# A change to a kernel

A Trainium2 kernel in Tile for eight cores. Each change is traced through the code before it is run; then its result is given, and at the end why.

## The inputs

From the reference program:

~~~python
kernel_name = 'mk_xattn_ffn_d1_seqx_r4_c04711'
~~~

The reference program's inputs, by name, type and shape, before any split over the cores:

~~~text
x: bfloat16 [4, 512, 256]
ctx_1024: bfloat16 [4, 512, 256]
L0_xattn_Wq: bfloat16 [256, 256]
L0_xattn_bq: bfloat16 [256]
L0_xattn_Wk: bfloat16 [256, 256]
L0_xattn_bk: bfloat16 [256]
L0_xattn_Wv: bfloat16 [256, 256]
L0_xattn_bv: bfloat16 [256]
L0_xattn_Wo: bfloat16 [256, 256]
L0_xattn_bo: bfloat16 [256]
L0_ffn_w1: bfloat16 [1024, 256]
L0_ffn_b1: bfloat16 [1024]
L0_ffn_w2: bfloat16 [256, 1024]
L0_ffn_b2: bfloat16 [256]
~~~

## The kernel

This version passes the check below.

~~~python
import numpy as np
import concourse.bass as bass
import concourse.tile as tile
from concourse import mybir
from concourse.libnrt import (
    PhysicalAddress,
    get_dma_mask_from_physical,
    logical_to_physical_core_id,
)
from concourse.kernels.custom_comms.operand import DstId, remote_transfer
BF = mybir.dt.bfloat16
FP16 = mybir.dt.float16
F32 = mybir.dt.float32
ALU = mybir.AluOpType
ACT = mybir.ActivationFunctionType
AX = mybir.AxisListType
ENG = mybir.EngineType
ALL8 = ("core_a", "core_b", "hbm")
L = 512
MAGIC = 1536.0
def input_shard_spec():
    batch = (("core_a", "core_b"), None, None)
    return {
        "x": batch,
        "ctx_1024": batch,
        "L0_xattn_Wq": ("hbm", None),
        "L0_xattn_bq": ("hbm",),
        "L0_xattn_Wk": ("hbm", None),
        "L0_xattn_bk": ("hbm",),
        "L0_xattn_Wv": ("hbm", None),
        "L0_xattn_bv": ("hbm",),
        "L0_ffn_w1": (ALL8, None),
        "L0_ffn_w2": (None, ALL8),
    }
def _tables():
    p = np.arange(128)
    m = np.arange(128)
    fwd = np.zeros((128, 2, 2, 2, 128))
    for tt in range(2):
        t = (2 * p + tt)[:, None]
        for par in range(2):
            ang = 2 * np.pi * (((2 * m + par)[None, :] * t) % L) / L
            fwd[:, tt, par, 0] = np.cos(ang)
            fwd[:, tt, par, 1] = np.sin(ang)
        fwd[:, tt, 0, 1, 0] = (-1.0) ** t[:, 0]
    fwd /= 16.0
    inv = np.zeros((128, 2, 3, 256))
    tau = np.arange(256)[None, :]
    for par in range(2):
        ang = 2 * np.pi * (((2 * m + par)[:, None] * tau) % L) / L
        inv[:, 0, par] = 2 * np.cos(ang)
        inv[:, 1, par] = 2 * np.sin(ang)
    inv[0, 0, 0] = 1.0
    inv[0, 1, 0] = (-1.0) ** tau[0]
    inv[:, :, 2] = -inv[:, :, 1]
    ident = np.eye(128)
    head = (p[:, None] // 16 == np.arange(8)[None, :]).astype(float)
    ind = np.zeros((128, 4, 32))
    ind[:, 0] = np.concatenate([head, head, head, head], 1)
    ind[:, 1] = np.concatenate([head, -head, head, -head], 1)
    ind[:, 2:4] = -ind[:, 0:2]
    dm = np.zeros((128, 16))
    for h in range(8):
        dm[h, h] = dm[8 + h, h] = 0.5
        dm[h, 8 + h] = 0.5
        dm[8 + h, 8 + h] = -0.5
    row = np.zeros((128, 128))
    row[0, 0] = L / 16.0
    f16 = np.float16
    sel = np.zeros((128, 128))
    for h in range(8):
        sel[h, h::8] = 1.0
    e0 = np.zeros((128, 128))
    e0[0] = 1.0
    cst = np.concatenate([ident, np.zeros((128, 128)), ind.reshape(128, 128), dm, row, sel, e0], 1).astype(f16)
    cst[:, 128:256] = (np.eye(128).astype(np.uint16) * 0x3F80).view(f16)
    return fwd.reshape(128, 1024).astype(f16), inv.reshape(128, 1536).astype(f16), cst
def kernel(tc, ins, outs):
    nc = tc.nc
    with (
        tc.sbuf_pool(name="sb", bufs=1) as sb,
        tc.psum_pool(name="psA", bufs=2) as psA,
        tc.psum_pool(name="psB", bufs=3) as psB,
        tc.psum_pool(name="psC", bufs=2) as psC,
        tc.psum_pool(name="psF", bufs=1) as psF,
        tc.manual_schedule(engines={ENG.PE, ENG.DVE, ENG.Activation, ENG.Pool}),
    ):
        _body(tc, nc, ins, outs, sb, psA, psB, psC, psF)
def _body(tc, nc, ins, outs, sb, psA, psB, psC, psF):
    out = outs[0]
    fwd_np, inv_np, cst_np = _tables()
    fwd_d = nc.inline_tensor(fwd_np, name="dft_fwd")
    inv_d = nc.inline_tensor(inv_np, name="dft_inv")
    cst_d = nc.inline_tensor(cst_np, name="consts")
    NC = cst_np.shape[1]
    x_d, ctx_d = ins["x"], ins["ctx_1024"]
    V, S, G, T = nc.vector, nc.scalar, nc.gpsimd, nc.tensor
    def row(ap):
        return ap.unsqueeze(0)
    def t(shape, dt, name):
        return sb.tile(shape, dt, name=name)
    def pa(shape, dt, name):
        return psA.tile(shape, dt, name=name, tag="A")
    def pb(shape, dt, name):
        return psB.tile(shape, dt, name=name, tag="B")
    def pcc(shape, dt, name):
        return psC.tile(shape, dt, name=name, tag="C")
    x_sb = t([128, 4, 256], BF, "x_sb")
    c_sb = t([128, 4, 256], BF, "c_sb")
    fwd = t([128, 2, 2, 2, 128], FP16, "fwd")
    inv = t([128, 2, 3, 256], FP16, "inv")
    cst = t([128, NC], FP16, "cst")
    wkq = t([128, 2, 256], BF, "wkq")
    wv = t([128, 256], BF, "wv")
    wo = t([128, 2, 256], BF, "wo")
    w12 = t([128, 2, 256], BF, "w12")
    bqk = t([128, 3, 128], BF, "bqk")
    b2 = t([128, 256], BF, "b2")
    bo = t([128, 256], BF, "bo")
    b1 = t([128, 1024], BF, "b1")
    xo = t([128, 2, 256], BF, "xo")
    def half(ap, h):
        return ap[0, h * 256 : (h + 1) * 256, :].rearrange("(p t) d -> p (t d)", t=2)
    def hv(tl, h):
        return tl[:, 2 * h : 2 * h + 2, :].rearrange("p t d -> p (t d)")
    dma = nc.sync.dma_start
    dma(hv(x_sb, 0), half(x_d, 0))
    dma(hv(x_sb, 1), half(x_d, 1))
    dma(
        c_sb[:].rearrange("p (h t) d -> p h (t d)", h=2),
        ctx_d[0, :, :].rearrange("(h p t) d -> p h (t d)", h=2, t=2),
    )
    dma(fwd[:].rearrange("p a b c d -> p (a b c d)"), fwd_d[:, :])
    dma(w12[:, 0], ins["L0_ffn_w1"][:, :])
    dma(w12[:, 1].rearrange("p (t f) -> p t f", t=2), ins["L0_ffn_w2"][:, :].rearrange("(t p) f -> p t f", p=128))
    dma(cst[:], cst_d[:, :])
    dma(wkq[:, 0], ins["L0_xattn_Wk"][:, :])
    dma(wkq[:, 1], ins["L0_xattn_Wq"][:, :])
    dma(wv[:], ins["L0_xattn_Wv"][:, :].rearrange("(h k) d -> k h d", k=16))
    dma(wo[:], ins["L0_xattn_Wo"][:, :].rearrange("(t p) c -> p t c", p=128))
    dma(bqk[:, 1, :], row(ins["L0_xattn_bk"][:]).broadcast_to([128, 128]))
    dma(bqk[:, 0, :], row(ins["L0_xattn_bq"][:]).broadcast_to([128, 128]))
    dma(bqk[:, 2, :], row(ins["L0_xattn_bv"][:]).broadcast_to([128, 128]))
    dma(inv[:].rearrange("p a b c -> p (a b c)"), inv_d[:, :])
    pid = nc.sync.partition_id()
    dma(xo[:], x_d[0, bass.ds((pid % 2) * 256, 256), :].rearrange("(t p) d -> p t d", p=128))
    dma(bo[:], row(ins["L0_xattn_bo"][:]).broadcast_to([128, 256]))
    dma(b1[:], row(ins["L0_ffn_b1"][:]).broadcast_to([128, 1024]))
    id16 = cst[:, 0:128]
    ident = cst[:, 128:256].bitcast(BF)
    ind = cst[:, 256:384].rearrange("p (a b) -> p a b", a=4)
    dmask = cst[0:16, 384:400]
    dc0 = cst[:, 400:528]
    sel = cst[0:16, 528:656]
    ones0 = cst[:, 656:784]
    zf = t([128, 512], BF, "zf")
    V.memset(zf[:], 0.0)
    eps = t([128, 1], F32, "eps")
    V.memset(eps[:], 1e-5)
    warm = t([128, 1], F32, "warm")
    S.preload_act_table_set("natural_log_exp_and_others")
    ones_f = t([128, 128], F32, "ones_f")
    G.memset(ones_f[:], 1.0 / (1024 * 256))
    mcol = t([128, 1], BF, "mcol")
    G.memset(mcol[:], -1.0 / 256)
    self_ = t([16, 128], F32, "self")
    mhalf = t([128, 1], F32, "mhalf")
    G.memset(mhalf[:], -0.5)
    half_ = t([128, 1], F32, "half")
    G.memset(half_[:], 0.5)
    pf = psF.tile([128, 512], F32, name="pf")
    def fill(n, cols=512):
        for _ in range(n):
            T.matmul(pf[:, 0:cols], lhsT=zf[:, 0:128], rhs=zf[:, 0:cols], start=True, stop=True)
    absall = t([128, 8, 2], F32, "absall")
    wall = [t([128, 8, 256], BF, f"wall{k}") for k in range(2)]
    oall = t([128, 2, 2, 128], FP16, "oall")
    yall = t([128, 2, 8, 256], BF, "yall")
    cm = tc.collective(
        replica_groups=[list(range(8))],
        shared_outs=[absall[:], wall[0][:], wall[1][:], oall[:], yall[:]],
        sems=12,
    )
    cc = cm.__enter__()
    s_abs, l_own, *rest = cc.sems
    s_w, s_pair, s_y = rest[0:2], rest[2:4], (rest[4:7], rest[7:10])
    groups = (((1, 2, 3), (4, 5), (6, 7)), ((1,), (2, 3, 4, 5), (6, 7)))
    st = t([128, 4, 6], F32, "st")
    mv = t([128, 4, 2], F32, "mv")
    lnv = t([128, 4], F32, "lnv")
    rstd = t([128, 4], F32, "rstd")
    V.bn_stats(st[:, 0, :], x_sb[:, 0, :])
    V.bn_stats(st[:, 1, :], x_sb[:, 1, :])
    V.bn_aggr(mv[:, 0, :], st[:, 0, :])
    V.bn_aggr(mv[:, 1, :], st[:, 1, :])
    V.bn_stats(st[:, 2, :], x_sb[:, 2, :])
    V.bn_stats(st[:, 3, :], x_sb[:, 3, :])
    V.bn_aggr(mv[:, 2, :], st[:, 2, :])
    V.bn_aggr(mv[:, 3, :], st[:, 3, :])
    for hh in range(2):
        r = slice(2 * hh, 2 * hh + 2)
        S.activation(lnv[:, r], mv[:, r, 1], ACT.Ln, bias=eps[:])
        S.activation(rstd[:, r], lnv[:, r], ACT.Exp, scale=-0.5)
    ce = t([128, 2, 256], FP16, "ce")
    cd = t([128, 2, 256], FP16, "cd")
    G.tensor_tensor(ce[:], c_sb[:, 0:2, :], c_sb[:, 2:4, :], ALU.add)
    G.tensor_tensor(cd[:, 1], c_sb[:, 1, :], c_sb[:, 3, :], ALU.subtract)
    G.dma_start(out=b2[:], in_=row(ins["L0_ffn_b2"][:]).broadcast_to([128, 256]))
    xn = t([128, 4, 256], FP16, "xn")
    for i in range(4):
        if i == 2:
            V.tensor_tensor(cd[:, 0], c_sb[:, 0, :], c_sb[:, 2, :], ALU.subtract)
        V.tensor_scalar(xn[:, i, :], x_sb[:, i, :], mv[:, i, 0:1], rstd[:, i : i + 1], ALU.subtract, ALU.mult)
    xe = t([128, 2, 256], FP16, "xe")
    xd = t([128, 2, 256], FP16, "xd")
    V.tensor_tensor(xe[:], xn[:, 0:2, :], xn[:, 2:4, :], ALU.add)
    V.tensor_tensor(xd[:], xn[:, 0:2, :], xn[:, 2:4, :], ALU.subtract)
    part = t([128, 2], F32, "part")
    junk = t([128, 256], BF, "junk")
    S.activation(junk[:], w12[:, 0], ACT.Abs, accum_out=part[:, 0:1])
    S.activation(junk[:], w12[:, 1], ACT.Abs, accum_out=part[:, 1:2])
    inc = cc.remote_dma_broadcast_einops(absall[:], part[:], remote_sem=s_abs, repeat="R p f -> S p R f", local_sem=l_own)
    def dft_part(pp, par, src):
        for dt_ in range(2):
            for tt in range(2):
                T.matmul(
                    pp[dt_][:, :, par, :],
                    lhsT=src[:, tt, dt_ * 128 : (dt_ + 1) * 128],
                    rhs=fwd[:, tt, par, :, :],
                    start=tt == 0,
                    stop=tt == 1,
                )
    wT = t([128, 3, 2, 128], BF, "wT")
    fill(10)
    cfp = [pb([128, 2, 2, 128], F32, f"cf_ps{d}") for d in range(2)]
    xfp = [[p([128, 2, 128], F32, f"xf_ps{cs}{d}") for d, p in enumerate(ps)] for cs, ps in enumerate(((pcc, pcc), (pb, pa)))]
    dft_part(cfp, 0, ce)
    dft_part(cfp, 1, cd)
    ps = pa([128, 3, 2, 128], BF, "ps_wT")
    for k in range(2):
        for d in range(2):
            T.transpose(ps[:, k, d, :], wkq[:, k, d * 128 : (d + 1) * 128], ident)
    def dft_x(par, src):
        for cs in range(2):
            for d in range(2):
                for tt in range(2):
                    T.matmul(
                        xfp[cs][d][:, par, :],
                        lhsT=src[:, tt, d * 128 : (d + 1) * 128],
                        rhs=fwd[:, tt, par, cs, :],
                        start=tt == 0,
                        stop=tt == 1,
                    )
    dft_x(0, xe)
    dft_x(1, xd)
    cf = t([128, 2, 2, 2, 128], FP16, "cf")
    S.copy(cf[:, 0], cfp[0][:])
    S.copy(wT[:, 0:2], ps[:, 0:2])
    V.tensor_copy(cf[:, 1], cfp[1][:])
    cc.wait_inc(s_abs, inc, acquire=[absall[:]])
    xf = t([128, 2, 2, 2, 128], FP16, "xf")
    tot = t([128, 2], F32, "tot")
    V.tensor_reduce(tot[:], absall[:].rearrange("p r k -> p k r"), AX.X, ALU.add)
    for cs in range(2):
        S.copy(xf[:, 0, cs], xfp[cs][0][:])
        V.tensor_copy(xf[:, 1, cs], xfp[cs][1][:])
    def proj(f, k, cs, p):
        for dt_ in range(2):
            T.matmul(
                p[:],
                lhsT=wT[:, k, dt_, :],
                rhs=f[:, dt_, cs],
                start=dt_ == 0,
                stop=dt_ == 1,
            )
            if dt_ == 0 and cs == 0:
                T.matmul(
                    p[:, 0, 0:1],
                    lhsT=bqk[:, 1 - k, :],
                    rhs=dc0[:, 0:1],
                    start=False,
                    stop=False,
                    skip_group_check=True,
                )
    wop = t([128, 2, 256], BF, "wop")
    for j in range(2):
        for ct in range(2):
            G.tensor_copy(
                wop[:, j, ct * 128 : (ct + 1) * 128].rearrange("p (k h) -> p k h", h=8),
                wo[:, j, ct * 128 : (ct + 1) * 128].rearrange("p (h k) -> p k h", k=16),
            )
    K = t([128, 2, 2, 128], FP16, "K")
    KX = t([128, 2, 128], FP16, "KX")
    G.memset(K[:, 1, 0, 0:1], 0.0)
    kf = [pb([128, 2, 128], F32, f"kf{cs}") for cs in range(2)]
    qf = [pcc([128, 2, 128], F32, f"qf{cs}") for cs in range(2)]
    def flat(ap):
        return ap.rearrange("p a b -> p (a b)")
    proj(cf, 0, 0, kf[0])
    proj(cf, 0, 1, kf[1])
    proj(xf, 1, 0, qf[0])
    for d in range(2):
        T.transpose(ps[:, 2, d, :], wv[:, d * 128 : (d + 1) * 128], ident)
    proj(xf, 1, 1, qf[1])
    pm = pa([128, 2], F32, "pm")
    T.matmul(pm[:], lhsT=ones_f[:], rhs=tot[:], start=True, stop=True)
    S.copy(K[:, 0], kf[0][:])
    S.copy(flat(K[:, 1])[:, 1:256], flat(kf[1][:])[:, 1:256])
    S.copy(KX[:, 0, 0:1], kf[1][:, 0, 0:1])
    S.copy(wT[:, 2], ps[:, 2])
    G.tensor_copy(flat(KX[:])[:, 1:256], flat(K[:, 0])[:, 1:256])
    qs = t([128, 2, 128], FP16, "qs")
    P1 = t([128, 2, 2, 128], FP16, "P1")
    P2 = t([128, 2, 2, 128], FP16, "P2")
    V.tensor_tensor(P1[:, 0], qf[0][:], K[:, 0], ALU.mult)
    S.copy(qs[:], qf[0][:])
    mw = t([128, 4], F32, "mw")
    V.tensor_scalar(mw[:, 0:2], pm[:], 1e-5, None, ALU.max)
    V.tensor_tensor(P1[:, 1], qf[1][:], K[:, 1], ALU.mult)
    V.tensor_tensor(P2[:, 1], qf[1][:], KX[:], ALU.mult)
    V.tensor_tensor(P2[:, 0], qs[:], K[:, 1], ALU.mult)
    vf = [pb([128, 2, 128], F32, f"vf{cs}") for cs in range(2)]
    for cs in range(2):
        for par in range(2):
            dc = cs == 0 and par == 0
            for dt_ in range(2):
                T.matmul(
                    vf[cs][:, par, :],
                    lhsT=cf[:, dt_, cs, par, :],
                    rhs=wT[:, 2, dt_, :],
                    start=dt_ == 0,
                    stop=dt_ == 1 and not dc,
                )
            if dc:
                T.matmul(
                    vf[cs][:, par, :],
                    lhsT=dc0,
                    rhs=bqk[:, 2, :].rearrange("p (h k) -> p k h", k=16),
                    start=False,
                    stop=True,
                )
    Vv = t([128, 2, 2, 128], FP16, "Vv")
    VX = t([128, 2, 128], FP16, "VX")
    S.copy(Vv[:, 0], vf[0][:])
    S.copy(flat(Vv[:, 1]), flat(vf[1][:]))
    S.copy(VX[:], vf[0][:])
    S.copy(VX[0:1, 0, :], vf[1][0:1, 0, :])
    S.copy(Vv[0:1, 1, 0, :], zf[0:1, 0:128])
    SC = 256.0 / (L * 16)
    gt = t([128, 2, 256], BF, "gt")
    lt = t([128, 2, 256], BF, "lt")
    qw = t([128, 2, 256], BF, "qw")
    def below(k):
        V.tensor_scalar(lt[:, k], w12[:, k], thr[:, 2 + k : 3 + k], None, ALU.is_lt)
    def above(k):
        V.tensor_scalar(gt[:, k], w12[:, k], thr[:, k : k + 1], None, ALU.is_gt)
    thr = t([128, 4], F32, "thr")
    G.tensor_scalar(thr[:, 0:2], mw[:, 0:2], 0.5, None, ALU.mult)
    G.tensor_scalar(thr[:, 2:4], mw[:, 0:2], -0.5, None, ALU.mult)
    G.tensor_scalar(lt[:, 1], w12[:, 1], thr[:, 3:4], None, ALU.is_lt)
    Psb = t([128, 2, 2, 32], FP16, "Psb")
    pP = [pa([128, 2, 32], F32, f"pP{cs}") for cs in range(2)]
    for cs, P in ((0, P1), (1, P2)):
        for par in range(2):
            for j in range(2) if cs == 0 else (1, 0):
                T.matmul(
                    pP[cs][:, par, :],
                    lhsT=P[:, j, par, :],
                    rhs=ind[:, par + (2 if cs and j == 0 else 0), :],
                    start=j == cs,
                    stop=j == 1 - cs,
                )
    corr = pa([32, 256], F32, "corr")
    order = [(0, 0), (0, 1), (1, 0), (1, 1)]
    V.tensor_scalar(Psb[:, 0], pP[0][:], SC, None, ALU.mult)
    V.tensor_scalar(Psb[:, 1], pP[1][:], SC, None, ALU.mult)
    below(0)
    above(0)
    idQ = t([128, 128], FP16, "idQ")
    V.tensor_scalar(idQ[:], id16, 127.0, None, ALU.mult)
    V.tensor_copy(self_[:], sel)
    G.tensor_tensor(qw[:, 0], gt[:, 0], lt[:, 0], ALU.subtract)
    G.tensor_scalar(gt[:, 1], w12[:, 1], thr[:, 1:2], None, ALU.is_gt)
    G.tensor_tensor(qw[:, 1], gt[:, 1], lt[:, 1], ALU.subtract)
    xb = t([128, 2, 256], F32, "xb")
    xm = t([128, 2], F32, "xm")
    xc0 = t([128, 2, 256], FP16, "xc0")
    for n, (cs, par) in enumerate(order):
        T.matmul(corr[:], lhsT=Psb[:, cs, par, :], rhs=inv[:, cs, par, :], start=n == 0, stop=n == 3)
    v16 = t([32, 16], F32, "v16")
    v8 = t([32, 8], F32, "v8")
    V.max(v16[:, 0:8], corr[:])
    swap = [(i ^ 8) for i in range(32)]
    nown = t([32, 1], F32, "nown")
    V.tensor_scalar(nown[:], v16[:, 0:1], -1.0, None, ALU.mult)
    V.stream_shuffle(v16[:, 8:16], v16[:, 0:8], swap)
    nb = t([32, 1], F32, "nb")
    V.tensor_reduce(nb[:], v16[:], AX.X, ALU.max, negate=True)
    V.max(v8[:], v16[:])
    pwo = pcc([128, 2, 256], BF, "pwo")
    pwm = pcc([128, 2], F32, "pwm")
    for ct in range(2):
        for j in range(2):
            T.transpose(pwo[:, ct, j * 128 : (j + 1) * 128], wop[:, j, ct * 128 : (ct + 1) * 128], ident)
    for ct in range(2):
        for j in range(2):
            T.matmul(pwm[:, ct : ct + 1], lhsT=wop[:, j, ct * 128 : (ct + 1) * 128], rhs=mcol[:], start=j == 0, stop=j == 1)
    fill(1)
    pw = [pb([128, 2, 128], BF, f"pw{k}") for k in range(2)]
    def turn_w(k):
        for d in range(2):
            T.transpose(pw[k][:, d, :], qw[:, k, d * 128 : (d + 1) * 128], ident)
    turn_w(0)
    fill(3)
    Ex = t([16, 256], FP16, "Ex")
    S.activation(Ex[:], corr[0:16, :], ACT.Exp, bias=nown[0:16, :])
    shift = t([16, 1], F32, "shift")
    S.activation(shift[:], v16[0:16, 0:1], ACT.Exp, bias=nb[0:16, :])
    dm = t([16, 16], FP16, "dm")
    S.activation(dm[:], dmask, ACT.Copy, scale=shift[:])
    qwT = t([128, 2, 256], BF, "qwT")
    S.copy(qwT[:, 0], pw[0][:].rearrange("p a b -> p (a b)"))
    inc = cc.remote_dma_broadcast_einops(
        wall[0][:], qwT[:, 0], remote_sem=s_w[0], repeat="R p f -> S p R f", local_sem=l_own
    )
    E6 = t([16, 6], F32, "E6")
    ssum = t([16, 1], F32, "ssum")
    S.activation(E6[:], v8[0:16, 0:6], ACT.Exp, bias=nb[0:16, :], accum_out=ssum[:])
    woT = t([128, 2, 256], BF, "woT")
    S.copy(woT[:], pwo[:])
    W = t([16, 256], FP16, "W")
    V.scalar_tensor_tensor(W[:], corr[0:16, :], v8[0:16, 5:6], Ex[:], ALU.is_ge, ALU.mult)
    def residual(i):
        V.scalar_tensor_tensor(xb[:, i], xo[:, i], 1.0, bo[:], ALU.mult, ALU.add, accum_out=xm[:, i : i + 1])
    residual(0)
    pW = pa([128, 2, 16], F32, "pW")
    for tt in range(2):
        T.matmul(pW[:, tt, :], lhsT=W[:].rearrange("h (p t) -> h t p", t=2)[:, tt, :], rhs=dm[:], start=True, stop=True)
    fill(1)
    WT = t([128, 2, 16], FP16, "WT")
    V.tensor_copy(WT[:], pW[:])
    residual(1)
    V.tensor_scalar(xm[:], xm[:], -1.0 / 256, None, ALU.mult)
    pF = pb([128, 2, 2, 8], F32, "pF")
    for cs in range(2):
        for par in range(2):
            for tt in range(2):
                T.matmul(
                    pF[:, cs, par, :],
                    lhsT=fwd[:, tt, par, cs, :],
                    rhs=WT[:, tt, par * 8 : par * 8 + 8],
                    start=tt == 0,
                    stop=tt == 1,
                )
    turn_w(1)
    S.copy(qwT[:, 1], pw[1][:].rearrange("p a b -> p (a b)"))
    woC = t([128, 2, 256], FP16, "woC")
    wom = t([128, 2], F32, "wom")
    S.copy(wom[:], pwm[:])
    for ct in range(2):
        S.activation(woC[:, ct], pwo[:, ct], ACT.Identity, bias=wom[:, ct : ct + 1])
    for i in range(2):
        S.activation(xc0[:, i], xb[:, i], ACT.Identity, bias=xm[:, i : i + 1])
    prs = pa([128, 1], F32, "prs")
    T.matmul(prs[:], lhsT=self_[:], rhs=ssum[:], start=True, stop=True)
    fill(3)
    Fs = t([128, 2, 2, 8], FP16, "Fs")
    V.tensor_copy(Fs[:], pF[:])
    PA = t([128, 2, 2, 128], FP16, "PA")
    PB = t([128, 2, 2, 128], FP16, "PB")
    RI = t([128, 2, 2, 128], FP16, "RI")
    def hk(ap):
        return ap.rearrange("p a (k h) -> p a k h", h=8)
    def bc(cs):
        return Fs[:, cs].unsqueeze(2).broadcast_to([128, 2, 16, 8])
    V.tensor_tensor(hk(PA[:, 0]), hk(Vv[:, 0]), bc(0), ALU.mult)
    V.tensor_tensor(hk(PB[:, 0]), hk(Vv[:, 1]), bc(1), ALU.mult)
    G.tensor_tensor(hk(PB[:, 1]), hk(VX[:]), bc(1), ALU.mult)
    cc.remote_dma_broadcast_einops(
        wall[1][:], qwT[:, 1], remote_sem=s_w[1], repeat="R p f -> S p R f", local_sem=l_own
    )
    rc = t([128, 1], F32, "rc")
    V.reciprocal(rc[:], prs[:])
    V.tensor_tensor(RI[:, 0], PA[:, 0], PB[:, 0], ALU.subtract)
    V.tensor_tensor(hk(PA[:, 1]), hk(Vv[:, 1]), bc(0), ALU.mult)
    V.tensor_tensor(RI[:, 1], PA[:, 1], PB[:, 1], ALU.add)
    woQ = t([128, 2, 256], FP16, "woQ")
    V.reciprocal(mw[:, 3:4], mw[:, 0:1])
    V.tensor_scalar(woQ[:], woC[:], 127.0, None, ALU.mult)
    V.tensor_scalar(mw[:, 2:3], mw[:, 3:4], ((1.0 + 1e-5) / 256) ** 0.5, None, ALU.mult)
    osb = t([128, 2, 2, 128], FP16, "osb")
    po = [[pool([128, 128], F32, f"po{i}{hf}") for hf, pool in enumerate((pcc, pb))] for i in range(2)]
    for cs in range(2):
        for i in range(2):
            for hf in range(2):
                for par in range(2):
                    T.matmul(
                        po[i][hf][:],
                        lhsT=RI[:, cs, par, :],
                        rhs=inv[:, cs, par + (hf if par else 0), i * 128 : (i + 1) * 128],
                        start=cs + par == 0,
                        stop=cs + par == 2,
                    )
    for i in range(2):
        V.tensor_scalar(osb[:, i, 0], po[i][0][:], rc[:], None, ALU.mult)
        S.activation(osb[:, i, 1], po[i][1][:], ACT.Copy, scale=rc[:])
        for arm in tc.SwitchCoreId([ENG.Pool], n=128):
            me = arm.logical % 8
            node = arm.node_id_4 & 1
            transfers = []
            taken = 0
            for hf in (0, 1):
                pd = logical_to_physical_core_id(arm.logical - me % 2 + hf, node, trn_type="TRN2")
                to = PhysicalAddress.from_phys(pd)
                free = get_dma_mask_from_physical(arm.pa.phys, pd) & ~taken
                eng = [e for e in range(16) if free >> e & 1][:8]
                mask = sum(1 << e for e in eng)
                taken |= mask
                assert len(eng) == 8
                transfers.append(
                    remote_transfer(
                        dst_ids=[DstId(rid=to.rid, pnc=to.pnc)],
                        dma_engine_mask=mask,
                        remote_sem=s_pair[i].sem,
                        src=osb[:, i, hf],
                        dst=oall[:, i, me % 2],
                    )
                )
            cc.remote_dma_fused(transfers, local_sem=l_own)
        cc.wait_inc(s_pair[i], 16, acquire=[oall[:, i]])
    cc.wait_inc(
        l_own,
        3 * G.remote_dma_broadcast_local_sem_inc + 32,
        acquire_for_writing=[part[:], qwT[:], osb[:]],
        block_collective=True,
    )
    for k in range(2):
        cc.wait_inc(s_w[k], inc, acquire=[wall[k][:]])
    S.preload_act_table_set("gelu_and_others")
    xc = [pcc([128, 257], F32, f"xc{i}") for i in range(2)]
    xs = [pb([128, 257], F32, f"xs{i}") for i in range(2)]
    xr = pb([128, 2, 256], F32, "xr")
    VS = ((1.0 + 1e-5) / 256) ** 0.5 / 127
    for i in range(2):
        V.memset(xs[i][:, 256:257], 1e-10)
        V.memset(xc[i][:, 256:257], 1e-5 / VS)
    def head(p, i, eye):
        T.matmul(p[:, 0:256], lhsT=eye, rhs=xc0[:, i, :], start=True, stop=False)
    def heads(p, i, w):
        for s in range(2):
            T.matmul(p[:, 0:256], lhsT=oall[:, i, s, :], rhs=w[:, s, :], start=False, stop=s == 1)
    for i in range(2):
        head(xs[i], i, id16)
        head(xc[i], i, idQ[:])
    for i in range(2):
        heads(xs[i], i, woC)
        heads(xc[i], i, woQ)
    def rows(i, parts):
        for k in parts:
            if k < 2:
                T.matmul(xr[:, i], lhsT=ones0, rhs=(bo, b2)[k][:], start=k == 0, stop=False)
            elif k == 2:
                T.matmul(xr[:, i], lhsT=ident, rhs=xo[:, i, :], start=False, stop=False)
            else:
                T.matmul(xr[:, i], lhsT=oall[:, i, k - 3, :], rhs=woT[:, k - 3, :], start=False, stop=k == 4)
    rows(0, range(5))
    xqT = t([128, 2, 2, 128], BF, "xqT")
    x1b = t([128, 2, 256], F32, "x1b")
    xsq = t([128, 257], BF, "xsq")
    mx = [t([128, 8], F32, f"mx_{i}") for i in range(2)]
    q16 = [t([128, 256], FP16, f"q16_{i}") for i in range(2)]
    dg = t([128, 128], BF, "dg")
    xq = t([128, 256], BF, "xq")
    def var(i):
        S.activation(xsq[:], xc[i][:], ACT.Square, scale=mw[:, 2:3], accum_out=mx[i][:, 1:2])
        G.tensor_tensor(mx[i][:, 3:4], mx[i][:, 1:2], half_[:], ALU.pow)
    def amax(i):
        V.tensor_reduce(mx[i][:, 4:5], xs[i][:], AX.X, ALU.max, apply_absolute_value=True)
    def inv_amax(i):
        V.reciprocal(mx[i][:, 5:6], mx[i][:, 4:5])
    def quant(i):
        V.tensor_scalar(q16[i][:], xc[i][:, 0:256], mx[i][:, 5:6], MAGIC, ALU.mult, ALU.add)
    def bias_scale(i):
        V.tensor_scalar(dg[:], ident, mx[i][:, 3:4], mx[i][:, 5:6], ALU.mult, ALU.mult)
    def inv_rms(i):
        V.reciprocal(mx[i][:, 7:8], mx[i][:, 3:4])
    def deq(i):
        V.tensor_tensor(mx[i][:, 6:7], mx[i][:, 4:5], mx[i][:, 7:8], ALU.mult)
    px = [pa([128, 2, 128], (FP16, BF)[i], f"px_{i}") for i in range(2)]
    def turn(i):
        for d in range(2):
            T.transpose(px[i][:, d, :], (q16[0], xq)[i][:, d * 128 : (d + 1) * 128], (id16, ident)[i])
    var(0)
    amax(0)
    inv_amax(0)
    quant(0)
    turn(0)
    bias_scale(0)
    var(1)
    S.activation(xqT[:, 0], px[0][:], ACT.Copy, bias=-MAGIC)
    S.copy(x1b[:, 0], xr[:, 0])
    inv_rms(0)
    amax(1)
    deq(0)
    inv_amax(1)
    inv_rms(1)
    quant(1)
    deq(1)
    V.tensor_scalar(xq[:], q16[1][:], -MAGIC, mx[1][:, 6:7], ALU.add, ALU.mult)
    ph = {}
    def bias1(i, n):
        ph[i, n] = (pb, pcc)[i]([128, 512], F32, f"ph_{i}{n}")
        T.matmul(ph[i, n][:], lhsT=(dg[:], ones0)[i], rhs=b1[:, n * 512 : (n + 1) * 512], start=True, stop=False)
    bias1(1, 0)
    bias1(0, 0)
    h = t([128, 2, 1026], BF, "h")
    am = t([128, 2, 8], F32, "am")
    sq = t([128, 1024], BF, "sq")
    hq = t([128, 2, 1024], FP16, "hq")
    hT = t([128, 2, 8, 128], BF, "hT")
    pt = {}
    def ffn1(i, n):
        for d in range(2):
            T.matmul(
                ph[i, n][:],
                lhsT=xqT[:, i, d, :],
                rhs=wall[0][:, 4 * n : 4 * n + 4, d * 128 : (d + 1) * 128],
                start=False,
                stop=d == 1,
            )
        S.activation(h[:, i, n * 512 : (n + 1) * 512], ph[i, n][:], ACT.Gelu, scale=1.0 if i else mx[i][:, 6:7])
    V.memset(h[:, :, 1024:1025], 1e-5 * 1e-5**0.5)
    def absmax(i, n):
        src = h[:, i, n * 512 : (n + 1) * 512 + (2 - i) * n]
        dst = am[:, i, n : n + 1] if n or i else h[:, i, 1025:1026]
        V.tensor_reduce(dst, src, AX.X, ALU.max, apply_absolute_value=True)
    def scale(i):
        if i:
            V.tensor_scalar(am[:, i, 3:4], am[:, i, 1:2], am[:, i, 0:1], 1.0 / 127.0, ALU.max, ALU.mult)
            y_scale(0)
        else:
            V.tensor_scalar(am[:, i, 3:4], am[:, i, 1:2], 1.0 / 127.0, None, ALU.mult)
        V.reciprocal(am[:, i, 4:5], am[:, i, 3:4])
        V.tensor_scalar(hq[:, i], h[:, i, 0:1024], am[:, i, 4:5], MAGIC, ALU.mult, ALU.add)
    pieces = (((0, 3), (3, 6), (6, 8)), ((0, 2), (2, 4), (4, 8)))
    def transposes(i):
        pt[i] = [p([128, b - a, 128], FP16, f"pt_{i}{a}") for (a, b), p in zip(pieces[i], (pa, pa, pcc))]
        for (a, b), p in zip(pieces[i], pt[i]):
            for f in range(a, b):
                T.transpose(p[:, f - a, :], hq[:, i, f * 128 : (f + 1) * 128], id16)
    def integers(i, k):
        a, b = pieces[i][k]
        S.activation(hT[:, i, a:b], pt[i][k][:], ACT.Copy, bias=-MAGIC)
    def ffn2(i, pools):
        py = [p([128, 256 // len(pools)], F32, f"py_{i}{c}") for c, p in enumerate(pools)]
        for fs in [range(*k) for k in pieces[i]]:
            for c, p in enumerate(py):
                n = 256 // len(pools)
                for f in fs:
                    T.matmul(
                        p[:],
                        lhsT=hT[:, i, f, :],
                        rhs=wall[1][:, f, c * n : (c + 1) * n],
                        start=f == 0,
                        stop=f == 7,
                    )
        return py
    def rms_a(i):
        S.activation(sq[:], h[:, i, 0:1024], ACT.Square, accum_out=am[:, i, 5:6])
    def rms_b(i):
        G.tensor_scalar(am[:, i, 5:6], am[:, i, 5:6], 1.0 / 1024.0, 1e-5, ALU.mult, ALU.add)
        G.tensor_tensor(am[:, i, 6:7], am[:, i, 5:6], mhalf[:], ALU.pow)
    def y_scale(i):
        V.scalar_tensor_tensor(am[:, i, 7:8], am[:, i, 6:7], am[:, i, 3:4], mw[:, 1:2], ALU.mult, ALU.mult)
    def result(i, py, c):
        n = py[c].shape[-1]
        k = slice(c * n, (c + 1) * n)
        V.scalar_tensor_tensor(yall[:, i, 0, k], py[c][:], am[:, i, 7:8], x1b[:, i, k], ALU.mult, ALU.add)
    ov = out[:, :, :].rearrange("b (s i p) d -> p i (b s) d", s=2, i=2)
    def send(i, c, pieces):
        k = slice(c * 256 // pieces, (c + 1) * 256 // pieces)
        for arm in tc.SwitchCoreId([ENG.Pool], n=256):
            me = arm.logical % 8
            node = arm.node_id_4 & 1
            phys = [logical_to_physical_core_id(arm.logical - me + r, node, trn_type="TRN2") for r in range(8)]
            to = PhysicalAddress.from_phys(phys[0])
            masks = [get_dma_mask_from_physical(q, phys[0]) for q in phys]
            for sem, g in zip(s_y[i], groups[i]):
                if me in g:
                    cc.remote_dma_fused(
                        [
                            remote_transfer(
                                dst_ids=[DstId(rid=to.rid, pnc=to.pnc)],
                                dma_engine_mask=masks[me],
                                remote_sem=sem.sem,
                                src=yall[:, i, 0, k],
                                dst=yall[:, i, me, k],
                            )
                        ],
                        local_sem=l_own,
                    )
                    if i and c:
                        n = (1 + pieces) * bin(masks[me]).count("1")
                        cc.wait_inc(l_own, n, acquire_for_writing=[yall[:, :, 0]], block_collective=True)
                if not me and c == pieces - 1:
                    n = pieces * sum(bin(masks[r]).count("1") for r in g)
                    cc.wait_inc(sem, n, acquire=[yall[:, i, g[0] : g[-1] + 1]])
    def store():
        for arm in tc.SwitchCoreId([ENG.SP], n=256):
            if arm.logical % 8:
                continue
            for i in range(2):
                for g in groups[i]:
                    r = slice(0 if g[0] == 1 else g[0], g[-1] + 1)
                    nc.sync.dma_start(ov[:, i, r], yall[:, i, r])
    ffn1(0, 0)
    bias1(0, 1)
    ffn1(0, 1)
    turn(1)
    absmax(0, 0)
    V.tensor_copy(xqT[:, 1], px[1][:])
    rms_a(0)
    rows(1, range(5))
    bias1(1, 1)
    ffn1(1, 0)
    ffn1(1, 1)
    absmax(0, 1)
    scale(0)
    rms_b(0)
    transposes(0)
    for k in range(3):
        integers(0, k)
    absmax(1, 0)
    absmax(1, 1)
    scale(1)
    py0 = ffn2(0, (pcc,))
    transposes(1)
    rms_a(1)
    integers(1, 0)
    integers(1, 1)
    S.copy(x1b[:, 1], xr[:, 1])
    result(0, py0, 0)
    V.tensor_scalar(hT[:, 1, 4:8], pt[1][2][:], -MAGIC, None, ALU.add)
    rms_b(1)
    send(0, 0, 1)
    py1 = ffn2(1, (pcc, pa))
    y_scale(1)
    V.tensor_copy(am[:, 1, 2:3], x1b[:, 1, 255:256])
    for c in range(2):
        result(1, py1, c)
        send(1, c, 2)
    store()
    cm.__exit__(None, None, None)
~~~

## The check

Each version is built for the chip and then run in the instruction-level simulator with its race detector on. The run must end, and the outputs must be finite and agree with the reference within bounds. A version can fail by a data race, a semaphore race, a deadlock, NaN or inf, wrong values, a read of memory that it has not written, or a refusal by the build. The simulator fills memory that was never written with NaN and refuses most reads of bytes that still belong to an earlier tile. Tile gives a tile its slot at its first write; tiles of one tag take their slots in the order in which the code first writes them, while other ready work may be reordered; a deadlock over slots is found when the kernel is built.

## Change 1, to the kernel above

~~~diff
--- before.py
+++ after.py
@@ -183,8 +183,8 @@
     )
     cc = cm.__enter__()
     s_abs, l_own, *rest = cc.sems
-    s_w, s_pair, s_y = rest[0:2], rest[2:4], (rest[4:7], rest[7:10])
-    groups = (((1, 2, 3), (4, 5), (6, 7)), ((1,), (2, 3, 4, 5), (6, 7)))
+    s_w, s_pair, s_y = rest[0:2], rest[2:4], (rest[4:6], rest[6:10])
+    groups = (((1, 2, 3), (4, 5, 6, 7)), ((1,), (2, 3), (4, 5), (6, 7)))
     st = t([128, 4, 6], F32, "st")
     mv = t([128, 4, 2], F32, "mv")
     lnv = t([128, 4], F32, "lnv")
~~~

### Trace

1. The diff has one hunk with two lines. The first re-cuts the list of collective semaphores: `s_y` becomes `(rest[4:6], rest[6:10])`, two semaphores for row block 0 and four for row block 1. The second re-cuts `groups`: block 0 to `(1,2,3)`, `(4,5,6,7)`; block 1 to `(1,)`, `(2,3)`, `(4,5)`, `(6,7)`. Touched: the semaphores of `send`, the waits on core 0, and the slot ranges of `yall` in `send` and `store`. No tile, PSUM tag or shape changes.

2. Does the slicing stay inside the allocation? `sems=12`, then `s_abs, l_own, *rest`, so `rest` has ten entries if twelve are handed out. `s_w` takes 0 and 1, `s_pair` 2 and 3, `s_y[0]` 4 and 5, `s_y[1]` 6 to 9. Every index from 0 to 9 is used once. No semaphore in `rest` is shared between the pair exchange and the final gather, nor between the two blocks.

3. Does `zip(s_y[i], groups[i])` drop a group? A shorter semaphore list would silently lose senders. Block 0: two semaphores, two groups. Block 1: four and four. Membership in block 0 is 1,2,3 then 4,5,6,7; in block 1 it is 1, then 2,3, then 4,5, then 6,7. Each core from 1 to 7 occurs once per block, and core 0 in none, since its own result is written locally by `result`.

4. Sender side by hand. Core 1, `send(0, 0, 1)`: the first group matches, one transfer goes to `yall[:, 0, 1, 0:256]` with `rest[4]`. In `send(1, 0, 2)` it sends columns 0:128 with `rest[6]`; in `send(1, 1, 2)` columns 128:256, same semaphore. Core 5: `rest[5]`, then `rest[8]` twice. Core 7: `rest[5]`, then `rest[9]` twice. Destination slots are `me`, so no two senders overlap.

5. Does the local wait still match? `if i and c` fires inside `if me in g`, once per sender, with `n = (1 + pieces) * bin(masks[me]).count("1")`, which is 3 times the mask's bit count. Each sender made one transfer in block 0 and two in block 1, with the same mask. Three transfers, three shares; regrouping leaves this count alone.

6. Does core 0 wait for the right amount? The pair exchange fixes the unit: two transfers with eight engines each meet `cc.wait_inc(s_pair[i], 16, ...)`, so one increment per engine bit. For block 0, `rest[5]` awaits the sum of the mask bits of 4,5,6,7, exactly the bits those four transfers post. For block 1, `rest[7]` awaits `2 * (bits of 2 + bits of 3)`, and each of the two cores posts its bits twice. Nothing else raises either semaphore, so each wait needs all its increments and cannot be met by a subset. The Trainium skill's DMA page warns that an intermediate count does not tell which bytes have landed; here only the full total is awaited.

7. Could two column halves on one semaphore be confused? For block 1 the wait runs only at `c == pieces - 1`, that is c=1, with `pieces` = 2. The total covers both halves of every member, so early completions of the second half cannot stand in for missing ones of the first.

8. Could the new wait order hang? Core 0 waits inside `send(0, 0, 1)` for `rest[4]` and `rest[5]` before its Pool queue proceeds to block 1. The senders' block 0 transfers depend on their own `result(0, ...)`, and nothing core 0 does after that wait feeds them: `wall` and `oall` exchanges are issued earlier in Pool's program order. In block 1 the waits run 6, 7, 8, 9, each independent of core 0. No cycle appears.

9. Do the acquires cover the stores? Block 0 acquires `yall[:, 0, 1:4]` and `[4:8]`; stores read 0:4 and 4:8. Block 1 acquires 1:2, 2:4, 4:6, 6:8; stores read 0:2, 2:4, 4:6, 6:8. Slot 0 comes from `result` on Vector, an ordinary tile write. The group `(1,)` gives start 0 because `g[0] == 1`. Every slot is stored once, by 2 + 4 = 6 DMAs. Each is at most 128 partitions by 4 by 256, and `(b s)` merges evenly because b steps two s steps.

10. The riskiest new access is the store of `yall[:, 0, 4:8]`, now hanging on a single four-sender semaphore; the line `n = pieces * sum(bin(masks[r]).count("1") for r in g)` closes it. No fault was found in the regrouping, and the forecast is a pass.

Verdict before the run: it passes the check (chance of passing: 94 in 100).

### Result

The version passed the check.

## Why change 1 passed

A near version failed with a semaphore race:

~~~text
concourse.bass_interp.WorkerRaceCondition: Worker process crashed during simulation: 7 (exit code 1), 8 (exit code 1)
Worker 7 raised bass_rust.SemaphoreRace: Pool (I-6253) clears semaphore 102:collective_1_88 from 136 to 0 but is not ordered after these increments of it, which may then land after it:
Pool (I-889) (incremented it to 88)
(The other workers' errors are in this exception's `raised`, and on stderr.)
~~~

From that version to this one:

~~~diff
--- before.py
+++ after.py
@@ -184,5 +184,5 @@
     cc = cm.__enter__()
     s_abs, l_own, *rest = cc.sems
-    s_w, s_pair, s_y = rest[0:2], rest[2:4], (rest[4:7], rest[7:10])
+    s_w, s_pair, s_y = rest[0:2], rest[2:4], (rest[4:6], rest[6:10])
     groups = (((1, 2, 3), (4, 5, 6, 7)), ((1,), (2, 3), (4, 5), (6, 7)))
     st = t([128, 4, 6], F32, "st")
~~~

The easiest place to break is `for sem, g in zip(s_y[i], groups[i]):`, because Python's `zip` stops at the shorter list without an error. The line `(rest[4:6], rest[6:10])` gives two semaphores for two groups and four for four, so every sender and every wait is emitted.

The near version has the same `groups` but keeps `(rest[4:7], rest[7:10])`. Block 1 then has three semaphores for four groups, and `(6, 7)` is dropped. Cores 6 and 7 still send block 0 through `rest[5]`. They never reach the block 1 body, where `if i and c` issues the blocking wait on `l_own`.

Their block 0 transfer therefore adds to `l_own` with no count announced for it in their arms. The join pads `l_own` there up to the largest count of the other arms, but that padding does not wait for the transfer. At the end only announced counts are waited for, so the clear is not ordered after that increment. This fits the message: a Pool clear from 136 to 0, unordered after an increment to 88, in workers 7 and 8, likely cores 6 and 7. The message names neither the buffer nor the core, so `l_own` is likely, not stated. Core 0 would also lack the acquire of `yall` slots 6 to 7 of block 1; the message does not report that effect.

On a chip. No chip run of this version is shown, and a pass in the simulator leaves that open.

The trace in hindsight. The forecast was right. Step 3 decided it by pairing list lengths for `zip`, and step 5 kept the sender's `l_own` total at three transfers. Step 8 is false: "Core 0 waits inside `send(0, 0, 1)` for `rest[4]` and `rest[5]` before its Pool queue proceeds to block 1". Those `cc.wait_inc` calls have no `block_collective=True`, so they execute nothing and hold no engine; later accesses to the acquired `yall` slices, here the stores, wait. In the same way, "the wait runs only at `c == pieces - 1`" in step 7 and "In block 1 the waits run 6, 7, 8, 9" in step 8 describe declarations, not waits that run at those points. The finding of no cycle in step 8 stands. The result settles the doubts about slot counts, local totals and hangs.

To carry over. When senders are regrouped over collective semaphores, compare the lengths of the lists that `zip` pairs for each block. A group dropped in block 1 also loses its senders' final blocking wait on the local semaphore.
